# A change to a kernel

A Trainium2 kernel in Tile for eight cores. Each change is traced through the code before it is run; then its result is given, and at the end why.

## The inputs

From the reference program:

~~~python
kernel_name = 'mk_recurrent_d2_jaxref_r4_41cfc6'
~~~

The reference program's inputs, by name, type and shape, before any split over the cores:

~~~text
L0_attn_x: bfloat16 [4, 1024, 256]
L0_attn_qkv_w: bfloat16 [256, 768]
L0_attn_qkv_b: bfloat16 [768]
L0_attn_proj_w: bfloat16 [256, 256]
L0_attn_proj_b: bfloat16 [256]
L0_attn_rel_bias: bfloat16 [127, 16]
L0_ffn_w_router: bfloat16 [256, 32]
L0_ffn_w_gate: bfloat16 [32, 256, 256]
L0_ffn_w_up: bfloat16 [32, 256, 256]
L0_ffn_w_down: bfloat16 [32, 256, 256]
L1_attn_Wq: bfloat16 [256, 256]
L1_attn_bq: bfloat16 [256]
L1_attn_Wk: bfloat16 [256, 256]
L1_attn_bk: bfloat16 [256]
L1_attn_Wv: bfloat16 [256, 256]
L1_attn_bv: bfloat16 [256]
L1_ffn_Wg: bfloat16 [256, 8]
L1_ffn_bg: bfloat16 [8]
L1_ffn_W1: bfloat16 [8, 256, 1024]
L1_ffn_b1: bfloat16 [8, 1024]
L1_ffn_W2: bfloat16 [8, 1024, 256]
L1_ffn_b2: bfloat16 [8, 256]
~~~

## The kernel

This version passes the check below. Parts that the changes do not touch are left out, as marked.

~~~python
from contextlib import ExitStack
import numpy as np
import ml_dtypes
import concourse.bass as bass
import concourse.tile as tile
from concourse import mybir
from concourse.replica_groups import get_dma_mask_from_physical, logical_to_physical_core_id
F32 = mybir.dt.float32
BF = mybir.dt.bfloat16
U32 = mybir.dt.uint32
AF = mybir.ActivationFunctionType
OP = mybir.AluOpType
AX = mybir.AxisListType
GROUPS = [list(range(8))]
NB = 129
def input_shard_spec():
    ax = ("core_a", "core_b", "hbm")
    return {
        "L0_attn_x": (("core_a", "core_b"), "hbm", None),
        "L0_ffn_w_gate": (ax, None, None),
        "L0_ffn_w_up": (ax, None, None),
        "L0_ffn_w_down": (ax, None, None),
    }
def _consts():
    bf = ml_dtypes.bfloat16
    p = np.arange(128)
    ident = np.eye(128)
    ustrict = (p[:, None] < p[None, :]).astype(np.float64)
    uincl = (p[:, None] <= p[None, :]).astype(np.float64)
    nlow = -(p[:, None] >= p[None, :]).astype(np.float64)
    ones = np.ones((128, 128))
    seg = np.tile((np.arange(128) % 32 != 0)[None, :], (128, 1))
    iorow = np.repeat(np.arange(192)[None, :], 128, 0)
    ca = np.concatenate([ident, ones, iorow], 1).astype(bf)
    seg8 = np.tile((np.arange(64) % 8 != 0)[None, :], (128, 1))
    cb = np.concatenate([ustrict, uincl, nlow, seg, seg8], 1).astype(bf)
# ... lines 37 to 50 left out
    iota32 = np.tile(1.0 * ex, (128, 1))
    B1 = np.tile(1024.0 * e4 + 128 * core, (128, 1))
    B2 = np.tile(4096.0 + 32 * e4 - 128 - 1024 * e4, (128, 1))
    coef = np.tile(128.0 - 32 * np.arange(4), (128, 1))
    col = np.tile(np.arange(32.0), (128, 1))
    pp = p[:, None].astype(np.float64)
    mh = np.tile(np.array([-0.5] * 4 + [0.5, -1.0, 0, 0]), (128, 1))
# ... lines 58 to 60 left out
    cval = np.tile((np.arange(8) // 2)[None, :], (128, 1))
# ... lines 62 to 73 left out
    def __init__(self, tc, engine):
        self._tc, self._engine = tc, engine
    def __getattr__(self, name):
        fn = getattr(self._engine, name)
        return lambda *a, **k: self._tc.keep_in_program_order(fn(*a, **k))
def kernel(tc, ins, outs):
    nc = tc.nc
    V, S, G, PE = (_InOrder(tc, e) for e in (nc.vector, nc.scalar, nc.gpsimd, nc.tensor))
    SP = nc.sync
# ... lines 83 to 90 left out
    x2_d = nc.dram_tensor("x2_d", [4, 128, 256], BF)
    hsel_d = nc.inline_tensor(hsel_np, name="hsel")
    y_all = nc.dram_tensor("y_all", [5, 8, 128, 256], BF)
    x_all = nc.dram_tensor("x_all", [128, 8, 1024], BF)
# ... lines 95 to 99 left out
    ):
        pb = l0ps.enter_context(tc.psum_pool(name="pb", bufs=2))
        def T(name, shape, dt=F32, tag=None):
            return sb.tile(shape, dt, name=name, tag=tag or name)
        def P1(shape=(128, 512), dt=F32):
            return pg.tile(list(shape), dt, name="pg1", tag="pg1")
        def P2(shape=(128, 1024), dt=F32):
            return pb.tile(list(shape), dt, name="pb1", tag="pb1")
        def AG(dst, src, pattern, stream, sizes=None):
            with tc.collective(replica_groups=GROUPS, shared_outs=[dst], sems=1, stream=stream) as cc:
                (recv,) = cc.sems
                inc = cc.remote_dma_broadcast_einops(dst, src, remote_sem=recv, repeat=pattern)
                cc.wait_inc(recv, inc, acquire=[dst])
# ... lines 113 to 135 left out
        def hold(inst, after, why):
            tc.add_manual_dep(
                inst.ins, after.ins.name, mybir.DependencyInfo(mybir.DependencyClass.Sync, mybir.DependencyReason.DATA), reason=why
            )
# ... lines 140 to 147 left out
        whr = T("whr", [128, 3, 2, 256], BF)
        bhr = T("bhr", [3, 256], BF)
        wg1 = T("wg1", [128, 2, 8], BF)
        bg1 = T("bg1", [1, 8], BF)
        b1r = T("b1r", [64, 128], BF)
        b2r = T("b2r", [8, 256], BF)
        it512 = T("it512", [128, 512], mybir.dt.int16)
# ... lines 155 to 157 left out
        def load_l0(after, which):
            for t, n in which:
                if n in ("gate", "up", "down"):
                    i = SP.dma_start(out=t[:].rearrange("p e k f -> p (e k) f"), in_=ins["L0_ffn_w_" + n][:, :, :].rearrange("e (k p) f -> p (e k) f", p=128))
                elif n == "w":
                    i = SP.dma_start(out=t[:], in_=ins["L0_attn_proj_w"][:, :].rearrange("(k p) e -> p k e", p=128))
                else:
                    i = SP.dma_start(out=t[:], in_=ins["L0_attn_proj_b"][:].unsqueeze(0))
                hold(i, after, "behind the routing exchange")
        def loads(after, items, depth):
            chain = [after] * depth
            for o, i in items:
                d = SP.dma_start(out=o, in_=i)
                hold(d, chain[-depth], "a few loads in flight")
                chain.append(d)
        def w12_(es):
            r = []
            for e in es:
                r.append((W1[:, e], ins["L1_ffn_W1"][e].rearrange("(k p) f -> p k f", p=128)))
                r.append((W2[:, e], ins["L1_ffn_W2"][e].rearrange("(t p) d -> p t d", p=128)))
            return r
        def load_l1(after):
            items = [(cf[:], cf_d[:, :])]
            items += [(whr[:, i], ins["L1_attn_W" + n][:, :].rearrange("(k p) d -> p k d", p=128)) for i, n in enumerate("qkv")]
            items.append((wg1[:], ins["L1_ffn_Wg"][:, :].rearrange("(k p) e -> p k e", p=128)))
            items.append((it512[:], it_d[:, :]))
            items += [(bhr[i : i + 1, :], ins["L1_attn_b" + n][:].unsqueeze(0)) for i, n in enumerate("qkv")]
            items.append((b1r[:], ins["L1_ffn_b1"][:, :].rearrange("e (t p) -> (e t) p", p=128)))
            items.append((bg1[:], ins["L1_ffn_bg"][:].unsqueeze(0)))
            items.append((b2r[:], ins["L1_ffn_b2"][:, :]))
            loads(after, items, 6)
        ident, ones, iorow, io192 = ca[:, 0:128], ca[:, 128:256], ca[:, 256:384], ca[:, 256:448]
        ustr, uinc, nlow, seg = (cb[:, 128 * i : 128 * i + 128] for i in range(4))
        iota32, B1, B2 = cs[:, 0:32], cs[:, 32:64], cs[:, 64:96]
# ... lines 192 to 194 left out
        myexp, prior, carsel = pc[:, 0:4], pc[:, 4:12], pc[:, 12:20]
        mm, tp = PE.matmul, PE.transpose
        vB = T("vB", [128, 8, 8, 2, 17], BF)
        G.memset(vB[:], 0.0)
# ... lines 199 to 203 left out
        G.tensor_copy(out=bias[:], in_=relT[:, ::-1, :].rearrange("q j h -> q h j"))
        i2 = T("i2", [64, 2, 64], BF)
        for w in range(2):
            G.tensor_copy(out=i2[:, w, :], in_=ident[0:64, 0:64])
        def transpose_all(src, nm, tag=None):
            dst = T(nm, [128, 2, 512], BF, tag=tag)
            for k in range(2):
                pt = P1((128, 1024), BF)
                for c in range(4):
                    tp(out=pt[:, c * 128 : c * 128 + 128], in_=src[:, c, k * 128 : k * 128 + 128], identity=ident)
                (S.copy if k else V.tensor_copy)(out=dst[:, k, :], in_=pt[:, 0:512])
            return dst
        junk = T("junk", [128, 512], BF)
# ... lines 217 to 220 left out
        def spin(n):
            jt = P1()
            for _ in range(n):
                mm(jt[:], junk[:, 0:128], junk[:], start=True, stop=True)
        spin(3)
        S.activation(out=warm[:], in_=one512[:, 0:1], func=AF.Sqrt)
# ... lines 227 to 238 left out
        V.tensor_copy(out=whl[:, :, 0, :], in_=wcn[:])
        V.tensor_tensor(out=whl[:, :, 1, :], in0=wcn[:], in1=whl[:, :, 0, :], op=OP.subtract)
        xT = T("xT", [128, 2, 512], BF)
        for k in range(2):
            pt = P1((128, 1024), BF)
            for c in range(4):
                tp(out=pt[:, c * 128 : c * 128 + 128], in_=x_sb[:, c, k * 128 : k * 128 + 128], identity=ident)
            (V.tensor_copy if k == 0 else S.copy)(out=xT[:, k, :], in_=pt[:, 0:512])
        iox = T("iox", [128, 128, 32], BF)
        def fill_iox(q):
            S.copy(out=iox[:, :, 8 * q : 8 * q + 8], in_=iorow.unsqueeze(2).to_broadcast([128, 128, 8]))
        fill_iox(0)
        for c in range(2, 4):
# ... lines 252 to 268 left out
        V.tensor_copy(out=pay[:], in_=ix8[:, :, 0])
        ev = T("ev", [128, 8, 4])
        spin(3)
        with tc.collective(replica_groups=GROUPS, shared_outs=[ev[:]], sems=1, stream="idx") as cc:
# ... lines 273 to 276 left out
            fill_iox(2)
            V.reciprocal(out=rs1[:], in_=rs1[:])
            xn = T("xn", [128, 4, 256], BF)
            for c in range(4):
                xn_last = V.tensor_scalar(xn[:, c, :], x_sb[:, c, :], mv1[:, c, 0:1], rs1[:, c : c + 1], OP.subtract, OP.mult)
            load_l0(xn_last, ((wg, "gate"), (wu, "up")))
            B432 = [128, 4, 32]
            oh = T("oh", B432, BF)
# ... lines 285 to 291 left out
        with tc.collective(replica_groups=GROUPS, shared_outs=[x_all[:, :, :]], sems=1, stream="xall") as cc:
# ... lines 293 to 295 left out
            pt = P1((128, 1024), BF)
            tp(out=pt[:, 0:6], in_=bq6[:], identity=ident[0:6, 0:6])
            V.tensor_scalar(bcol[:, 0:2], pt[:, 0:2], 0.25, None, OP.mult)
            V.tensor_copy(out=bcol[:, 2:6], in_=pt[:, 2:6])
# ... lines 300 to 306 left out
            def qk(m, o):
                pp_ = P1()
                cc_ = slice(o + m * 128, o + m * 128 + 128)
                for k in range(2):
                    mm(pp_[:], wqkv[:, k, cc_], xnT[:, k, :], start=(k == 0), stop=(k == 1))
                if o == 0:
                    S.activation(out=qT[:, m, :], in_=pp_[:], func=AF.Identity, scale=0.25, bias=bcol[:, m : m + 1])
                else:
                    S.activation(out=kT[:, m, :], in_=pp_[:], func=AF.Identity, bias=bcol[:, 2 + m : 3 + m])
            def kmask(engine, m, hs):
                ks = kT[:, m, :].rearrange("p (w k) -> p w k", w=8)
                for h in hs:
                    if engine is S:
                        S.activation(out=kM[:, m, :, h, :], in_=ks, func=AF.Copy, scale=hmask[:, h : h + 1])
                    else:
                        engine.tensor_scalar(kM[:, m, :, h, :], ks, hmask[:, h : h + 1], None, OP.mult)
# ... lines 323 to 325 left out
            MB = T("MB", [128, 2, 4, 32], BF)
            M = T("M", E3, BF)
# ... lines 328 to 341 left out
            pg3 = posg[:, 0:128].rearrange("p (e j) -> p e j", e=4)
            V.scalar_tensor_tensor(out=MB[:, 0], in0=pg3, scalar=160.0, in1=M[:], op0=OP.is_lt, op1=OP.mult)
            V.scalar_tensor_tensor(out=MB[:, 1], in0=pg3, scalar=128.0, in1=MB[:, 0], op0=OP.is_ge, op1=OP.mult)
            R2 = T("R2", E3)
# ... lines 346 to 352 left out
            RH = T("RH", [128, 2, 2, 4, 32], BF)
# ... lines 354 to 370 left out
            pay2 = T("pay2", [128, 32])
            S.copy(out=pay2[:], in_=posp[:, 128:160])
            lposp = T("lposp", B432)
            S.copy(out=lposp[:], in_=posp[:, 0:128].rearrange("p (c e) -> p c e", c=4))
            spin(3)
            kmask(V, 0, (0, 1, 2))
# ... lines 377 to 414 left out
        def v_proj(wq):
            pp_ = P1()
            for w in range(4):
                ww = 4 * wq + w
                for h2 in range(2):
                    o_ = pp_[64 * h2 : 64 * h2 + 64, w * 128 : w * 128 + 128]
                    for k in range(2):
                        mm(o_, xnT[:, k, 64 * ww : 64 * ww + 64], wv4[:, k, h2], start=(k == 0), stop=(k == 1))
            for h2 in range(2):
                ps = slice(64 * h2, 64 * h2 + 64)
                S.copy(out=vB[ps, 4 * wq : 4 * wq + 4, :, h2, 0:16], in_=pp_[ps, :].rearrange("p (w a d) -> p w a d", w=4, a=8))
        bpp = T("bpp", [1, 256], BF)
        sO = T("sO", [128, 4, 256], BF)
        aoT = T("aoT", [128, 2, 512], BF)
        aob = T("aob", [128, 4, 256], BF)
# ... lines 430 to 437 left out
                for w2 in range(2):
                    w = 2 * pr + w2
                    mm(
                        sl[64 * w2 : 64 * w2 + 64, :],
                        qT[:, m, 64 * w : 64 * w + 64],
                        kM[:, m, w].rearrange("p h k -> p (h k)"),
                        start=True,
                        stop=False,
                    )
                mm(sl, i2[:].rearrange("p a b -> p (a b)"), bias[:, 8 * m : 8 * m + 8, :].rearrange("p h k -> p (h k)"), start=False, stop=True)
            if reduce:
                a_smx(pr)
        def a_smx(pr):
            sp = at[pr]["sp"]
            smx = wk.tile([128, 16], BF, name="smx", tag="smx")
            with nc.allow_low_precision("softmax is invariant to the shift; bf16 max"):
                V.tensor_reduce(out=smx[:], in_=sp[:].rearrange("p (h k) -> p h k", h=16), axis=AX.X, op=OP.max, negate=True)
            at[pr]["smx"] = smx
        def a_max(pr):
            sp, smx = at[pr]["sp"], at[pr]["smx"]
            ptm = P1((128, 1024), BF)
            tp(out=ptm[0:16, 0:128], in_=smx[:], identity=ident)
            mT = wk.tile([16, 128], BF, name="mT", tag="mT")
            V.tensor_copy(out=mT[:], in_=ptm[0:16, 0:128])
            at[pr]["mT"] = mT
        def a_exp(pr):
            sp, mT = at[pr]["sp"], at[pr]["mT"]
            for m in range(2):
                mm(sp[:, 512 * m : 512 * m + 512], mT[:], hsel[:, 512 * m : 512 * m + 512], start=False, stop=True, skip_group_check=True)
            pe_ = wk.tile([128, 1024], BF, name="pe_", tag="pe_")
            S.activation(out=pe_[:], in_=sp[:], func=AF.Exp)
            at[pr]["pe"] = pe_
        def a_tr(pr, on_act=False):
            pe_ = at[pr]["pe"]
            pt = P1((128, 1024), BF)
            for hp in range(8):
                tp(out=pt[:, hp * 128 : hp * 128 + 128], in_=pe_[:, hp * 128 : hp * 128 + 128], identity=ident)
            pT = wk.tile([128, 1024], BF, name="pT", tag="pT")
            (S.copy if on_act else V.tensor_copy)(out=pT[:], in_=pt[:])
            at[pr]["pT"] = pT
        def a_av(pr):
            pT = at[pr]["pT"]
            op_ = P1()
            for w2 in range(2):
                w = 2 * pr + w2
                for hp in range(8):
                    mm(
                        op_[64 * w2 : 64 * w2 + 64, hp * 34 : hp * 34 + 34],
                        pT[:, hp * 128 + 64 * w2 : hp * 128 + 64 * w2 + 64],
                        vB[:, w, hp].rearrange("p a b -> p (a b)"),
                        start=True,
                        stop=True,
                    )
            o3 = op_[:, 0:272].rearrange("p (h d) -> p h d", h=16)
            rc = wk.tile([128, 16], F32, name="rc", tag="rc")
            V.reciprocal(out=rc[:], in_=o3[:, :, 16])
            V.tensor_tensor(
                out=aob[:, pr, :].rearrange("p (h d) -> p h d", h=16),
                in0=o3[:, :, 0:16],
                in1=rc[:].unsqueeze(2).to_broadcast([128, 16, 16]),
                op=OP.mult,
            )
        def a_aoT(pr):
            pt2 = P1((128, 1024), BF)
            for k in range(2):
                tp(out=pt2[:, k * 128 : k * 128 + 128], in_=aob[:, pr, k * 128 : k * 128 + 128], identity=ident)
            S.copy(out=aoT[:, :, pr * 128 : pr * 128 + 128], in_=pt2[:, 0:256].rearrange("p (k n) -> p k n", k=2))
        def a_out(pr):
            pp_ = P1()
            for k in range(2):
                mm(pp_[:, 0:256], aoT[:, k, pr * 128 : pr * 128 + 128], wp[:, k, :], start=(k == 0), stop=False)
            mm(pp_[:, 0:256], one512[:, 0:128], bpp[:], start=False, stop=True)
            S.mul(out=sO[:, pr, :], in_=pp_[:, 0:256], mul=0.5)
        WF = T("WF", [128, 3, 2, 258], BF)
        bF = T("bF", [128, 3, 258], BF)
        bhT = T("bhT", [128, 2, 3], BF)
        def wfreq(i):
            for m in range(2):
                pp_ = P1()
                for k in range(2):
                    mm(pp_[:, 0:258], whr[:, i, k, m * 128 : m * 128 + 128], fwd[:, k, :], start=(k == 0), stop=(k == 1))
                S.copy(out=WF[:, i, m, :], in_=pp_[:, 0:258])
            pp_ = P1()
            for k in range(2):
                mm(pp_[:, 0:258], bhT[:, k, i : i + 1].to_broadcast([128, 128]), fwd[:, k, :], start=(k == 0), stop=(k == 1))
            S.activation(out=bF[:, i, :], in_=pp_[:, 0:258], func=AF.Copy, scale=1.0 / 128)
        xgT = T("xgT", [128, 2, 4, 160], BF)
        y_sb = T("y_sb", [128, 5, 256], BF)
        hx = T("hx", [128, 4, 2, 160], BF)
        def x_tr(t, on_act=False):
            cp = S.copy if on_act else V.tensor_copy
            pt = P1((128, 1024), BF)
            for k in range(2):
                tp(out=pt[:, k * 128 : k * 128 + 128], in_=xg[:, t, k * 128 : k * 128 + 128], identity=ident)
            if t == 4:
                cp(out=xgT[:, :, :, 128:160], in_=pt[:, 0:256].rearrange("p (k e n) -> p k e n", k=2, e=4))
            else:
                cp(out=xgT[:, :, t, 0:128], in_=pt[:, 0:256].rearrange("p (k n) -> p k n", k=2))
        fu = {}
        def f_up(e, gate_now=True):
            for f in range(2):
                gu2 = P1()
                gp, up = gu2[:, 0:160], gu2[:, 160:320]
                for w, pp_ in ((wg, gp), (wu, up)):
                    for k in range(2):
                        mm(pp_, w[:, e, k, f * 128 : f * 128 + 128], xgT[:, k, e, :], start=(k == 0), stop=(k == 1))
                th = wk.tile([128, 160], F32, name="th", tag="th")
                S.activation(out=th[:], in_=gp, func=AF.Tanh, scale=0.5)
                fu[e, f] = gp, up, th
            if gate_now:
                f_gate(e)
        def f_gate(e):
            for f in range(2):
                gp, up, th = fu[e, f]
                gu = wk.tile([128, 160], F32, name="gu", tag="gu")
                V.scalar_tensor_tensor(out=gu[:], in0=th[:], scalar=1.0, in1=gp, op0=OP.add, op1=OP.mult)
                V.scalar_tensor_tensor(out=hx[:, e, f, :], in0=gu[:], scalar=0.5, in1=up, op0=OP.mult, op1=OP.mult)
        def f_down(e):
            yp = P1()
            for f in range(2):
                mm(yp[:, 0:256], hx[:, e, f, 0:128], wd[:, e, f, :], start=(f == 0), stop=(f == 1))
            S.copy(out=y_sb[:, e, :], in_=yp[:, 0:256])
        gpos = T("gpos", [128, 4])
        hidx = T("hidx", [128, 4], U32)
        hp = T("hp", [128, 4])
        hr = T("hr", [128, 4])
        pbm = T("pbm", [128, 32, 8])
        G.tensor_tensor(
            out=pbm[:], in0=ecnt[:].rearrange("p r e -> p e r"), in1=prior.unsqueeze(1).to_broadcast([128, 32, 8]), op=OP.mult
        )
        for n in (4, 2, 1):
            G.tensor_tensor(out=pbm[:, :, 0:n], in0=pbm[:, :, 0:n], in1=pbm[:, :, n : 2 * n], op=OP.add)
        G.tensor_tensor(out=lposp[:], in0=lposp[:], in1=pbm[:, :, 0].unsqueeze(1).to_broadcast(B432), op=OP.add)
        def land():
            V.tensor_tensor(out=tmp[:], in0=oh[:], in1=lposp[:], op=OP.mult)
            V.tensor_reduce(out=gpos[:], in_=tmp[:], axis=AX.X, op=OP.add)
            V.tensor_scalar(hp[:], gpos[:], 159.0, None, OP.min)
            V.scalar_tensor_tensor(out=hr[:], in0=hp[:], scalar=128.0, in1=b2s[:], op0=OP.is_ge, op1=OP.mult)
            V.tensor_tensor(out=b1s[:], in0=hp[:], in1=b1s[:], op=OP.add)
            V.tensor_tensor(out=hidx[:], in0=hr[:], in1=b1s[:], op=OP.add)
        v_proj(0)
        a_scores(0, between=5)
        a_scores(1, False)
        lm = T("lm", B432)
        V.tensor_tensor(out=lm[:], in0=lg, in1=mx8[:, :, 0:1].to_broadcast(B432), op=OP.subtract)
        a_max(0)
        x_tr(4, True)
        x_tr(0, True)
        a_smx(1)
        a_exp(0)
        x_tr(1)
        f_up(0, False)
        spin(2)
        x_tr(2, True)
        f_gate(0)
        a_max(1)
        f_up(1)
        x_tr(3, True)
        f_up(2)
        f_down(0)
        f_up(3)
        f_down(1)
        a_exp(1)
        a_tr(0)
        land()
        f_down(2)
        f_down(3)
        yo = P1()
        for f in range(2):
            for e in range(4):
                mm(yo[32 * e : 32 * e + 32, 0:256], hx[:, e, f, 128:160], wd[:, e, f, :], start=(f == 0), stop=(f == 1))
        ylast = S.copy(out=y_sb[:, 4, :], in_=yo[:, 0:256])
        loads(ylast, w12_((0, 1))[1:], 1)
        ydst = [y_all[t, :, :, :] for t in range(5)]
        with tc.collective(replica_groups=GROUPS, shared_outs=ydst, sems=1, stream="y") as cc:
            (recv,) = cc.sems
            inc = 0
            for t in range(5):
                inc += cc.remote_dma_broadcast_einops(ydst[t], y_sb[:, t, :], remote_sem=recv, repeat="R p f -> S R p f")
            a_scores(2)
            zs = T("zs", [128, 4])
            for c in range(4):
                S.activation(out=lm[:, c, :], in_=lm[:, c, :], func=AF.Exp, scale=rs1[:, c : c + 1], accum_out=zs[:, c : c + 1])
            v_proj(1)
            a_scores(3, False)
            a_max(2)
            a_smx(3)
            a_exp(2)
            a_tr(1)
            pp_ = P1()
            for k in range(2):
                mm(pp_[0:1, 0:256], bvc[:, k : k + 1], wp[:, k, :], start=(k == 0), stop=(k == 1))
            V.tensor_tensor(out=bpp[:], in0=pp_[0:1, 0:256], in1=bp[:], op=OP.add)
            a_max(3)
            a_av(0)
            a_tr(2, True)
            a_exp(3)
            a_av(1)
            a_aoT(0)
            a_av(2)
            a_tr(3)
            a_aoT(1)
            a_out(0)
            a_aoT(2)
            a_out(1)
            a_av(3)
            gate = T("gate", [128, 4])
            V.reciprocal(out=gate[:], in_=zs[:])
            ge = T("ge", [128, 4])
            V.scalar_tensor_tensor(out=ge[:], in0=gpos[:], scalar=160.0, in1=gate[:], op0=OP.is_lt, op1=OP.mult)
            a_out(2)
            a_aoT(3)
            a_out(3)
            pt = P1((128, 1024), BF)
            for k in range(2):
                tp(out=pt[:, 4 * k : 4 * k + 3], in_=bhr[:, k * 128 : k * 128 + 128], identity=ident[0:3, 0:3])
            bh_ps = pt
            b1T = T("b1T", [128, 64])
            pt = P1((128, 1024), BF)
            tp(out=pt[:, 0:64], in_=b1r[:], identity=ident[0:64, 0:64])
            b1_ps = pt
            cc.wait_inc(recv, inc, acquire=ydst)
        yt = T("yt", [128, 4, 256], BF, tag="relT")
        yrows = y_all[:, :, :, :].rearrange("t r p d -> (t r p) d")
        for c in range(4):
            ygat = G.indirect_dma_start(
                out=yt[:, c, :], out_offset=None, in_=yrows, in_offset=bass.IndirectOffsetOnAxis(ap=hidx[:, c : c + 1], axis=0)
            )
        loads(ygat, w12_((2, 3, 4)), 3)
        x2 = T("x2", [128, 4, 256], tag="wg")
        xn2 = T("xn2", [128, 4, 256], BF, tag="qT")
        x2T = T("x2T", [128, 2, 512], BF, tag="kT")
        bst = T("bst", [128, 4, 6])
        mv2 = T("mv2", [128, 4, 2])
        rs2 = T("rs2", [128, 4])
        r4 = T("r4", [128, 4, 256], tag="OHs")
        u2 = T("u2", [128, 4, 256], tag="wu")
        th2 = T("th2", [128, 4, 256], tag="wd")
        def x2_a(c):
            r = r4[:, c, :]
            V.scalar_tensor_tensor(out=r, in0=yt[:, c, :], scalar=ge[:, c : c + 1], in1=xn[:, c, :], op0=OP.mult, op1=OP.add)
            S.activation(out=th2[:, c, :], in_=r, func=AF.Tanh, scale=0.5)
            G.tensor_tensor(out=u2[:, c, :], in0=r, in1=sO[:, c, :], op=OP.mult)
        def x2_b(cs):
            for c in cs:
                V.scalar_tensor_tensor(out=u2[:, c, :], in0=th2[:, c, :], scalar=1.0, in1=u2[:, c, :], op0=OP.add, op1=OP.mult)
            for c in cs:
                V.tensor_tensor(out=x2[:, c, :], in0=u2[:, c, :], in1=x_sb[:, c, :], op=OP.add)
            for c in cs:
                V.bn_stats(out=bst[:, c, :], in_=x2[:, c, :])
            for c in cs:
                V.bn_aggr(out=mv2[:, c, :], in_=bst[:, c, :])
            cc_ = slice(cs[0], cs[-1] + 1)
            G.tensor_scalar(rs2[:, cc_], mv2[:, cc_, 1], 1e-5, None, OP.add)
            G.tensor_tensor(out=rs2[:, cc_], in0=rs2[:, cc_], in1=mh[:, 0 : len(cs)], op=OP.pow)
        def x2_c(c):
            cc_ = slice(c, c + 1)
            V.tensor_scalar(xn2[:, c, :], x2[:, c, :], mv2[:, cc_, 0], rs2[:, cc_], OP.subtract, OP.mult)
            pt = P1((128, 1024), BF)
            for k in range(2):
                tp(out=pt[:, k * 128 : k * 128 + 128], in_=xn2[:, c, k * 128 : k * 128 + 128], identity=ident)
            return S.copy(out=x2T[:, :, c * 128 : c * 128 + 128], in_=pt[:, 0:256].rearrange("p (k n) -> p k n", k=2))
        for c in range(4):
            x2_a(c)
        S.copy(out=bhT[:], in_=bh_ps[:, 0:8].rearrange("p (k n) -> p k n", k=2)[:, :, 0:3])
        S.copy(out=b1T[:], in_=b1_ps[:, 0:64])
        wfreq(0)
        x2_b((0, 1))
        x2_b((2, 3))
        wfreq(1)
        spin(4)
        x2_c(0)
        x2_c(1)
        xrow = [nc.scalar.dma_start(out=x2_d[0:2, :, :].rearrange("c p d -> p c d"), in_=xn2[:, 0:2, :])]
        wfreq(2)
        spin(4)
        x2_c(2)
        x2_last = x2_c(3)
        xrow.append(nc.scalar.dma_start(out=x2_d[2:4, :, :].rearrange("c p d -> p c d"), in_=xn2[:, 2:4, :]))
        loads(x2_last, w12_((5,)), 3)
        f = T("f", [128, 4, 3, 2, NB], BF, tag="vB")
        hr_ = T("hr_", [128, 4, 5, NB], tag="kM")
        mag, raw = hr_[:, :, 0:3, :], hr_[:, :, 3:5, :]
        xk = T("xk", [128, 4, 2, NB], BF, tag="aob")
        sqs = {1: T("sq1", [128, 3, 2, NB], F32, tag="wu"), 2: T("sq2", [128, 3, 2, NB], F32, tag="wd")}
        s1 = T("s1", [128, 4, 256], BF, tag="wd")
        def cmul(dst, a, b, conj):
            ta = wk.tile([128, 2, NB], F32, name="ta", tag="th")
            tb = wk.tile([128, 2, NB], F32, name="tb", tag="gu")
            V.tensor_tensor(out=ta[:], in0=a, in1=b, op=OP.mult)
            V.tensor_tensor(out=tb[:, 0, :], in0=a[:, 0, :], in1=b[:, 1, :], op=OP.mult)
            V.tensor_tensor(out=tb[:, 1, :], in0=a[:, 1, :], in1=b[:, 0, :], op=OP.mult)
            V.tensor_tensor(out=dst[:, 0, :], in0=ta[:, 0, :], in1=ta[:, 1, :], op=OP.add if conj else OP.subtract)
            V.tensor_tensor(out=dst[:, 1, :], in0=tb[:, 1, :], in1=tb[:, 0, :], op=OP.subtract if conj else OP.add)
        xk2 = lambda c: xk[:, c].rearrange("p a n -> p (a n)")
        def freq(c, i):
            pp_ = P1()
            for k in range(2):
                mm(pp_[:, 0:258], x2T[:, k, c * 128 : c * 128 + 128], WF[:, i, k, :], start=(k == 0), stop=False)
            mm(pp_[:, 0:258], ones, bF[:, i, :], start=False, stop=True)
            S.copy(out=f[:, c, i].rearrange("p a n -> p (a n)"), in_=pp_[:, 0:258])
            if c in (1, 2):
                S.activation(out=sqs[c][:, i].rearrange("p a n -> p (a n)"), in_=pp_[:, 0:258], func=AF.Square)
        def square(c, engine):
            sqs[c] = wk.tile([128, 3, 2, NB], F32, name="sq", tag="pe_")
            engine.tensor_tensor(out=sqs[c][:], in0=f[:, c], in1=f[:, c], op=OP.mult)
        def power(c):
            if c not in sqs:
                square(c, V)
            sq = sqs[c]
            V.tensor_tensor(out=mag[:, c], in0=sq[:, :, 0, :], in1=sq[:, :, 1, :], op=OP.add)
        def pairs(c):
            cmul(raw[:, c], f[:, c, 1], f[:, c, 2], False)
        def roots():
            mflat = mag[:].rearrange("p c b n -> p c (b n)")
            hold(S.activation(out=mflat, in_=mflat, func=AF.Sqrt), over, "after the conditional pass")
        def units(c):
            V.tensor_scalar(mag[:, c, 0:2, :], mag[:, c, 0:2, :], 1e-8, None, OP.add)
            V.scalar_tensor_tensor(out=mag[:, c, 1, :], in0=mag[:, c, 2, :], scalar=1e-8, in1=mag[:, c, 1, :], op0=OP.add, op1=OP.mult)
            V.reciprocal(out=mag[:, c, 1, :], in_=mag[:, c, 1, :])
            V.tensor_tensor(out=xk[:, c], in0=raw[:, c], in1=mag[:, c, 1, :].unsqueeze(1).to_broadcast([128, 2, NB]), op=OP.mult)
        def units_q(c):
            V.reciprocal(out=mag[:, c, 0, :], in_=mag[:, c, 0, :])
        tall = T("tall", [128, 8, 2])
        cd = T("cd", [128, 2, 2, 128], BF)
        def carry():
            totp = P1()
            for b in range(2):
                for c in range(4):
                    mm(totp[:, b : b + 1], xk2(c)[:, 128 * b : 128 * b + 128], ones[:, 0:1], start=(c == 0), stop=(c == 3))
            tot = T("tot", [128, 2])
            V.tensor_copy(out=tot[:], in_=totp[:, 0:2])
            AG(tall[:], tot[:], "R p f -> S p R f", "car")
        def carry_in():
            cm = T("cm", [128, 8, 2])
            G.tensor_tensor(out=cm[:], in0=tall[:], in1=carsel.unsqueeze(2).to_broadcast([128, 8, 2]), op=OP.mult)
            car = T("car", [128, 2])
            V.tensor_reduce(out=car[:], in_=cm[:].rearrange("p r b -> p b r"), axis=AX.X, op=OP.add)
            carh = T("carh", [128, 2], BF)
            carl = T("carl", [128, 2])
            V.tensor_copy(out=carh[:], in_=car[:])
            carf = T("carf", [128, 2])
            V.tensor_copy(out=carf[:], in_=carh[:])
            V.tensor_tensor(out=carl[:], in0=car[:], in1=carf[:], op=OP.subtract)
            for b in range(2):
                G.tensor_scalar(cd[:, b, 0, :], ident, carf[:, b : b + 1], None, OP.mult)
                G.tensor_scalar(cd[:, b, 1, :], ident, carl[:, b : b + 1], None, OP.mult)
        ob = {}
        def unbind_a(c):
            cp = P1()
            mm(cp[:, 0:258], uinc, xk2(c), start=True, stop=False)
            for c2 in range(c):
                mm(cp[:, 0:258], ones, xk2(c2), start=False, stop=False)
            for b in range(2):
                for a in range(2):
                    mm(cp[:, 128 * b : 128 * b + 128], ones, cd[:, b, a, :], start=False, stop=(a == 1 and b == 1))
            o_ = wk.tile([128, 2, NB], BF, name="o_", tag="o_")
            oc = wk.tile([128, 2, NB], F32, name="oc", tag="r")
            cmul(oc[:], cp[:, 0:258].rearrange("p (a n) -> p a n", a=2), f[:, c, 0], True)
            V.tensor_tensor(out=o_[:], in0=oc[:], in1=mag[:, c, 0, :].unsqueeze(1).to_broadcast([128, 2, NB]), op=OP.mult)
            ob[c] = o_
        def unbind_b(c):
            of = ob[c][:].rearrange("p a n -> p (a n)")
            pt2 = P1((128, 1024), BF)
            for k in range(2):
                tp(out=pt2[:, k * 128 : k * 128 + 128], in_=of[:, k * 128 : k * 128 + 128], identity=ident)
            oT = wk.tile([128, 2, 128], BF, name="oT", tag="oT")
            V.tensor_copy(out=oT[:], in_=pt2[:, 0:256].rearrange("p (k n) -> p k n", k=2))
            ob[c] = oT
        def unbind_c(c):
            oT = ob[c]
            pp_ = P1()
            for k in range(2):
                mm(pp_[:, 0:256], oT[:, k, :], inv[:, k, :], start=(k == 0), stop=(k == 1))
            V.tensor_scalar(s1[:, c, :], pp_[:, 0:256], 0.5, None, OP.mult)
        glp = P1()
        gl = glp[:, 0:32].rearrange("p (c e) -> p c e", c=4)
        for c in range(4):
            for k in range(2):
                mm(gl[:, c, :], x2T[:, k, c * 128 : c * 128 + 128], wg1[:, k, :], start=(k == 0), stop=False)
            mm(gl[:, c, :], one512[:, 0:128], bg1[:], start=False, stop=True)
        l0ps.close()
        pa = l0ps.enter_context(tc.psum_pool(name="pa", bufs=1))
        B48 = [128, 4, 8]
        l1 = T("l1", B48)
        V.tensor_copy(out=l1[:], in_=gl)
        m8 = T("m8", B48)
        i8 = T("i8", B48, U32)
        for c in range(4):
            V.max(out=m8[:, c, :], in_=l1[:, c, :])
        for c in range(4):
            V.max_index(out=i8[:, c, :], in_max=m8[:, c, :], in_values=l1[:, c, :])
        pe1 = T("pe1", B48)
        V.tensor_tensor(out=pe1[:], in0=m8[:], in1=m8[:, :, 0:1].to_broadcast(B48), op=OP.subtract)
        S.activation(out=pe1[:], in_=pe1[:], func=AF.Exp)
        for i in range(3):
            freq(0, i)
        for i in range(3):
            freq(1, i)
        z1 = T("z1", [128, 4])
        V.tensor_reduce(out=z1[:], in_=pe1[:], axis=AX.X, op=OP.add)
        if2 = T("if2", [128, 4, 2])
        V.tensor_copy(out=if2[:], in_=i8[:, :, 0:2])
        den = T("den", [128, 4])
        V.tensor_scalar(den[:], pe1[:, :, 1], 1.0, None, OP.add)
        V.scalar_tensor_tensor(out=den[:], in0=z1[:], scalar=1e-8, in1=den[:], op0=OP.mult, op1=OP.add)
        V.reciprocal(out=den[:], in_=den[:])
        w12 = T("w12", [128, 4, 2])
        V.tensor_tensor(out=w12[:], in0=pe1[:, :, 0:2], in1=den[:].unsqueeze(2).to_broadcast([128, 4, 2]), op=OP.mult)
        E8 = [128, 8, 8]
        ifj = if2[:].rearrange("p c k -> p (c k)")
        M2 = T("M2", E8, BF)
        V.tensor_tensor(
            out=M2[:], in0=ifj.unsqueeze(1).to_broadcast(E8), in1=iota32[:, 0:8].unsqueeze(2).to_broadcast(E8), op=OP.is_equal
        )
        M2f = M2[:].rearrange("p e j -> p (e j)")
        sc2 = T("sc2", [128, 64], BF)
        V.tensor_tensor_scan(out=sc2[:], data0=seg8, data1=M2f, initial=0.0, op0=OP.mult, op1=OP.add)
        wj = w12[:].rearrange("p c k -> p (c k)")
        wh = T("wh", [128, 8], BF)
        wl = T("wl", [128, 8])
        V.tensor_copy(out=wh[:], in_=wj)
        V.tensor_tensor(out=wl[:], in0=wj, in1=wh[:], op=OP.subtract)
        RH2 = T("RH2", [128, 4, 8, 8], BF)
        V.tensor_tensor(out=RH2[:, 0], in0=M2[:], in1=cval.unsqueeze(1).to_broadcast(E8), op=OP.mult)
        G.tensor_scalar(RH2[:, 1], M2[:], p1v, None, OP.mult)
        ok = [T("ok0", B48), T("ok1", B48)]
        for k in range(2):
            hot = M2[:].rearrange("p e (c k) -> p k c e", k=2)[:, k]
            G.tensor_tensor(out=ok[k][:], in0=hot, in1=w12[:, :, k : k + 1].to_broadcast(B48), op=OP.mult)
        cwb = T("cwb", B48, BF)
        G.tensor_tensor(out=cwb[:], in0=ok[0][:], in1=ok[1][:], op=OP.add)
        square(0, G)
        V.tensor_tensor(out=RH2[:, 2], in0=M2[:], in1=wh[:].unsqueeze(1).to_broadcast(E8), op=OP.mult)
        V.tensor_tensor(out=RH2[:, 3], in0=M2[:], in1=wl[:].unsqueeze(1).to_broadcast(E8), op=OP.mult)
        posq = P1()
        mm(posq[:, 0:64], nlow, M2f, start=True, stop=False)
        mm(posq[:, 0:64], ones, sc2[:], start=False, stop=True)
        pm = T("pm", E8)
        V.scalar_tensor_tensor(
            out=pm[:], in0=posq[:, 0:64].rearrange("p (e j) -> p e j", e=8), scalar=255.0, in1=M2[:], op0=OP.min, op1=OP.mult
        )
        row2 = T("row2", [128, 8])
        V.tensor_reduce(out=row2[:], in_=pm[:].rearrange("p e j -> p j e"), axis=AX.X, op=OP.add)
        lostb = T("lostb", [128, 8], BF)
        V.tensor_scalar(lostb[:], row2[:], 192.0, None, OP.is_ge)
        cwo = T("cwo", B48)
        lostk = lostb[:].rearrange("p (c k) -> p c k", c=4)
        for k in range(2):
            G.tensor_tensor(out=ok[k][:], in0=ok[k][:], in1=lostk[:, :, k : k + 1].to_broadcast(B48), op=OP.mult)
        G.tensor_tensor(out=cwo[:], in0=ok[0][:], in1=ok[1][:], op=OP.add)
        OH2 = T("OH2", [128, 8, 192], BF, tag="OHs")
        for j in range(8):
            V.tensor_scalar(OH2[:, j, :], io192, row2[:, j : j + 1], None, OP.is_equal)
        for i in range(3):
            freq(2, i)
        freq(3, 0)
        nlp = P1()
        mm(nlp[0:1, 0:8], ones[:, 0:1], lostb[:], start=True, stop=True)
        nlost = T("nlost", [1, 1], mybir.dt.int32)
        with nc.allow_low_precision("a count"):
            V.tensor_reduce(out=nlost[:], in_=nlp[0:1, 0:8], axis=AX.X, op=OP.add)
        slp = P1()
        RJ = lambda j: RH2[:].rearrange("p q e j -> p (q e) j")[:, :, j]
        for j in range(8):
            mm(slp[:, 0:32], OH2[:, j, 0:128], RJ(j), start=(j == 0), stop=(j == 7))
        for j in range(8):
            for h in range(2):
                mm(slp[64 * h : 64 * h + 64, 32:64], OH2[:, j, 128:192], RJ(j), start=(j == 0), stop=(j == 7))
        sl = T("sl", [128, 2, 4, 8])
        V.tensor_copy(out=sl[:].rearrange("p a q e -> p (a q e)"), in_=slp[:, 0:64])
        tv = T("tv", [128, 12])
        ws = T("ws", [128, 12])
        V.scalar_tensor_tensor(out=tv[:, 0:8], in0=sl[:, 0, 0], scalar=128.0, in1=sl[:, 0, 1], op0=OP.mult, op1=OP.add)
# ... lines 912 to 930 left out
        PT = [PTt[0][:, i] for i in range(4)] + [PTt[1 + i // 2][:, i % 2] for i in range(8)]
        PT = {t: PT[n] for n, t in enumerate(order)}
        def place(t):
            V.tensor_scalar(PT[t], it512[:], tv[:, t : t + 1], None, OP.is_equal)
# ... lines 935 to 937 left out
        pt = P1((128, 1024), BF)
        for c in range(4):
            tp(out=pt[0:8, c * 128 : c * 128 + 128], in_=cwb[:, c, :], identity=ident)
        S.copy(out=cwT[:], in_=pt[0:8, 0:512])
        acc = pa.tile([128, 1024], F32, name="acc", tag="acc")
        for b in range(2):
# ... lines 944 to 947 left out
        def g_tr(t):
            pt = P1((128, 1024), BF)
            for k in range(2):
                tp(out=pt[:, k * 128 : k * 128 + 128], in_=xg2[:, t, k * 128 : k * 128 + 128], identity=ident)
            if t < 8:
                V.tensor_copy(out=x2g[:, :, t, 0:128], in_=pt[:, 0:256].rearrange("p (k n) -> p k n", k=2))
            else:
                e = 2 * (t - 8)
                V.tensor_copy(out=x2g[:, :, e : e + 2, 128:192], in_=pt[:, 0:256].rearrange("p (k e n) -> p k e n", k=2, e=2))
        def up(e):
            hTs[e] = T("hT", [128, 8, 192], BF, tag=("wqkv", "whr")[e % 2])
            for q in range(4):
                pp_ = P1()
                for f2 in range(2):
                    ft = 2 * q + f2
                    for k in range(2):
                        mm(pp_[:, 192 * f2 : 192 * f2 + 192], W1[:, e, k, ft * 128 : ft * 128 + 128], x2g[:, k, e, :], start=(k == 0), stop=(k == 1))
                for f2 in range(2):
                    ft = 2 * q + f2
                    S.activation(out=hTs[e][:, ft, :], in_=pp_[:, 192 * f2 : 192 * f2 + 192], func=AF.Gelu_apprx_tanh, bias=b1T[:, e * 8 + ft : e * 8 + ft + 1])
        def evac(t, yp, on_dve=False):
            y_ = wk.tile([128, 256], BF, name="y2", tag=("y2", "y2", "y2t")[t // 4])
            if on_dve:
                V.tensor_scalar(y_[:], yp, ws[:, t : t + 1], None, OP.mult)
            else:
                S.activation(out=y_[:], in_=yp, func=AF.Copy, scale=ws[:, t : t + 1])
            yb[t] = y_
        def down(e, on_dve=False):
            yA = py.tile([128, 256], F32, name="yA", tag="yA")
            for ft in range(8):
                mm(yA[:], hTs[e][:, ft, 0:128], W2[:, e, ft, :], start=(ft == 0), stop=(ft == 7))
            evac(e, yA[:], on_dve)
        def tails(b, on_dve=False):
            yB = py.tile([128, 256], F32, name="yB", tag="yB")
            for ft in range(8):
                for h in range(2):
                    e = 2 * b + h
                    mm(yB[64 * h : 64 * h + 64, :], hTs[e][:, ft, 128:192], W2[:, e, ft, :], start=(ft == 0), stop=(ft == 7))
            evac(8 + b, yB[:], on_dve)
        def combine(t, last=False):
            for c in range(4):
                mm(ac(c), PT[t][:, c * 128 : c * 128 + 128], yb[t][:], start=False, stop=False)
        def overflow():
            ET = mybir.EngineType
            n = nc.values_load(nlost[0:1, 0:1], engines=(ET.PE, ET.Activation), min_val=0, max_val=1024)
            with tc.If(n > 0):
                for e in range(8):
                    for c in range(4):
                        hO = T("hO", [128, 8, 128], BF, tag="whr")
                        y_ = T("yO", [128, 256], BF, tag="wqkv")[:]
                        for q in range(2):
# ... lines 999 to 1003 left out
                            for f4 in range(4):
                                ft = 4 * q + f4
                                S.activation(out=hO[:, ft, :], in_=pp_[:, 128 * f4 : 128 * f4 + 128], func=AF.Gelu_apprx_tanh, bias=b1T[:, e * 8 + ft : e * 8 + ft + 1])
                        yo = P1()
                        for ft in range(8):
                            mm(yo[:, 0:256], hO[:, ft, :], W2[:, e, ft, :], start=(ft == 0), stop=(ft == 7))
                        last = S.activation(out=y_, in_=yo[:, 0:256], func=AF.Copy, scale=cwo[:, c, e : e + 1])
                        mm(ac(c), ident, y_, start=False, stop=False)
            return last
        py = l0ps.enter_context(tc.psum_pool(name="py", bufs=1))
        tiles = lambda b: (2 * b, 8 + b, 2 * b + 1)
        over = overflow()
        hold(S.activation(out=warm[:], in_=one512[:, 0:1], func=AF.Sqrt), over, "after the conditional pass")
# ... lines 1017 to 1024 left out
        V.tensor_tensor(out=ws[:, 0:8], in0=sl[:, 0, 2], in1=sl[:, 0, 3], op=OP.add)
# ... lines 1026 to 1080 left out
        for c in range(4):
            th3 = wk.tile([128, 256], F32, name="th2", tag="th2")
            S.activation(out=th3[:], in_=ac(c), func=AF.Tanh, scale=0.5)
            u = wk.tile([128, 256], F32, name="u", tag="gu")
            S.copy(out=u[:], in_=ac(c))
            r = wk.tile([128, 256], BF, name="r3", tag="r")
            V.scalar_tensor_tensor(out=r[:], in0=th3[:], scalar=1.0, in1=u[:], op0=OP.add, op1=OP.mult)
# ... lines 1088 to 1092 left out
        with tc.collective(replica_groups=GROUPS, shared_outs=odst, sems=4, stream="out") as cc:
            POOL = [mybir.EngineType.Pool]
            def rank0(arm):
                return logical_to_physical_core_id(arm.logical - arm.logical % 8, arm.node_id_4)
            def mask(arm, r):
                mine = logical_to_physical_core_id(arm.logical - arm.logical % 8 + r, arm.node_id_4)
                return get_dma_mask_from_physical(mine, rank0(arm))
# ... lines 1100 to 1116 left out
~~~

## The check

Each version is built for the chip and then run in the instruction-level simulator with its race detector on. The run must end, and the outputs must be finite and agree with the reference within bounds. A version can fail by a data race, a semaphore race, a deadlock, NaN or inf, wrong values, a read of memory that it has not written, or a refusal by the build. The simulator fills memory that was never written with NaN and refuses most reads of bytes that still belong to an earlier tile. Tile gives a tile its slot at its first write; tiles of one tag take their slots in the order in which the code first writes them, while other ready work may be reordered; a deadlock over slots is found when the kernel is built.

## Change 1, to the kernel above

~~~diff
--- before.py
+++ after.py
@@ -635,27 +635,6 @@
             a_av(1)
             a_aoT(0)
             a_av(2)
-            a_tr(3)
-            a_aoT(1)
-            a_out(0)
-            a_aoT(2)
-            a_out(1)
-            a_av(3)
-            gate = T("gate", [128, 4])
-            V.reciprocal(out=gate[:], in_=zs[:])
-            ge = T("ge", [128, 4])
-            V.scalar_tensor_tensor(out=ge[:], in0=gpos[:], scalar=160.0, in1=gate[:], op0=OP.is_lt, op1=OP.mult)
-            a_out(2)
-            a_aoT(3)
-            a_out(3)
-            pt = P1((128, 1024), BF)
-            for k in range(2):
-                tp(out=pt[:, 4 * k : 4 * k + 3], in_=bhr[:, k * 128 : k * 128 + 128], identity=ident[0:3, 0:3])
-            bh_ps = pt
-            b1T = T("b1T", [128, 64])
-            pt = P1((128, 1024), BF)
-            tp(out=pt[:, 0:64], in_=b1r[:], identity=ident[0:64, 0:64])
-            b1_ps = pt
             cc.wait_inc(recv, inc, acquire=ydst)
         yt = T("yt", [128, 4, 256], BF, tag="relT")
         yrows = y_all[:, :, :, :].rearrange("t r p d -> (t r p) d")
@@ -677,7 +656,8 @@
             r = r4[:, c, :]
             V.scalar_tensor_tensor(out=r, in0=yt[:, c, :], scalar=ge[:, c : c + 1], in1=xn[:, c, :], op0=OP.mult, op1=OP.add)
             S.activation(out=th2[:, c, :], in_=r, func=AF.Tanh, scale=0.5)
-            G.tensor_tensor(out=u2[:, c, :], in0=r, in1=sO[:, c, :], op=OP.mult)
+        def x2_u(c):
+            G.tensor_tensor(out=u2[:, c, :], in0=r4[:, c, :], in1=sO[:, c, :], op=OP.mult)
         def x2_b(cs):
             for c in cs:
                 V.scalar_tensor_tensor(out=u2[:, c, :], in0=th2[:, c, :], scalar=1.0, in1=u2[:, c, :], op0=OP.add, op1=OP.mult)
@@ -697,12 +677,37 @@
             for k in range(2):
                 tp(out=pt[:, k * 128 : k * 128 + 128], in_=xn2[:, c, k * 128 : k * 128 + 128], identity=ident)
             return S.copy(out=x2T[:, :, c * 128 : c * 128 + 128], in_=pt[:, 0:256].rearrange("p (k n) -> p k n", k=2))
-        for c in range(4):
-            x2_a(c)
-        S.copy(out=bhT[:], in_=bh_ps[:, 0:8].rearrange("p (k n) -> p k n", k=2)[:, :, 0:3])
-        S.copy(out=b1T[:], in_=b1_ps[:, 0:64])
+        gate = T("gate", [128, 4])
+        V.reciprocal(out=gate[:], in_=zs[:])
+        ge = T("ge", [128, 4])
+        V.scalar_tensor_tensor(out=ge[:], in0=gpos[:], scalar=160.0, in1=gate[:], op0=OP.is_lt, op1=OP.mult)
+        a_tr(3)
+        a_aoT(1)
+        a_out(0)
+        a_aoT(2)
+        x2_a(0)
+        x2_u(0)
+        x2_a(1)
+        a_out(1)
+        x2_u(1)
+        a_av(3)
+        a_out(2)
+        x2_a(2)
+        x2_u(2)
+        a_aoT(3)
+        x2_b((0, 1))
+        x2_a(3)
+        a_out(3)
+        x2_u(3)
+        pt = P1((128, 1024), BF)
+        for k in range(2):
+            tp(out=pt[:, 4 * k : 4 * k + 3], in_=bhr[:, k * 128 : k * 128 + 128], identity=ident[0:3, 0:3])
+        S.copy(out=bhT[:], in_=pt[:, 0:8].rearrange("p (k n) -> p k n", k=2)[:, :, 0:3])
+        b1T = T("b1T", [128, 64])
+        pt = P1((128, 1024), BF)
+        tp(out=pt[:, 0:64], in_=b1r[:], identity=ident[0:64, 0:64])
+        S.copy(out=b1T[:], in_=pt[:, 0:64])
         wfreq(0)
-        x2_b((0, 1))
         x2_b((2, 3))
         wfreq(1)
         spin(4)
~~~

### Trace

1. Hunks in diff order.
 - Hunk 1 removes the tail of the "y" collective body: `a_tr(3)`, `a_aoT(1..3)`, `a_out(0..3)`, `a_av(3)`, gate/ge, and the two P1 tiles `bh_ps` and `b1_ps`. `cc.wait_inc(recv, inc, acquire=ydst)` now follows `a_av(2)`.
 - Hunk 2 splits the Pool product out of `x2_a` as `x2_u(c)`, which touches u2 (tag wu), r4 (tag OHs) and sO.
 - Hunk 3 re-adds everything after the gather, mixed with `x2_a`, `x2_u` and `x2_b((0, 1))`. The copies into bhT and b1T now follow their transposes directly, and the later `x2_b((0, 1))` is gone.

2. Does every removed call come back exactly once? Removed: tr(3); aoT 1, 2, 3; out 0, 1, 2, 3; av(3); gate, ge; two transposes. Re-added: tr(3), aoT(1), out(0), aoT(2), out(1), av(3), out(2), aoT(3), out(3), gate, ge, both transposes. `x2_a`, `x2_u` each run for c = 0, 1, 2, 3. `x2_b((0, 1))` and `x2_b((2, 3))` each run once. Nothing is lost or doubled.

3. Are sO rows written before `x2_u` reads them? `a_out(pr)` writes `sO[:, pr, :]`. The order is out(0) then u(0); out(1) then u(1); out(2) then u(2); out(3) then u(3). r4 row c comes from `x2_a(c)`, always earlier. Tile records a read-after-write from ACT (sO) and DVE (r4) to the Pool read. No read precedes its write.

4. The attention chain. `a_av(pr)` writes aob[:, pr], `a_aoT(pr)` reads it, and `a_out(pr)` reads aoT columns pr*128.
 - pr=0: av(0), aoT(0) were earlier, in the collective; then out(0).
 - pr=1: av(1) earlier, aoT(1), out(1).
 - pr=2: av(2) earlier, aoT(2), out(2).
 - pr=3: `a_exp(3)` earlier sets at[3]["pe"], then tr(3), av(3), aoT(3), out(3).
 bpp is written in the collective before any `a_out`. The chain holds for all four.

5. gate and ge. zs is written by ACT `accum_out` in the collective, gpos by `land()` before it. `ge` is computed before `x2_a(0)`, and the Python names exist when the function is called. Closed by `V.scalar_tensor_tensor(out=ge[:], ...)` standing ahead of `x2_a(0)`.

6. `x2_b((0, 1))` now runs before `x2_a(3)` and `x2_u(3)`. It reads th2, u2 rows 0 and 1 (written by x2_a(0), x2_a(1), x2_u(0), x2_u(1)), x_sb, and writes u2 (in place), x2, bst, mv2, rs2 for columns 0 to 1. Rows 2 and 3 get the same in the later call, after u(2) and u(3). `x2_c(0)` and `x2_c(1)` come after both. Values are those of the previous order.

7. Can in-order engines form a cycle? `_InOrder` pins each queue.
 - PE: tr3, aoT1, out0, aoT2, out1, av3, out2, aoT3, out3, bh, b1, wfreq(0).
 - ACT: copy aoT1, mul 0, copy aoT2, tanh 0, tanh 1, mul 1, mul 2, tanh 2, copy aoT3, tanh 3, mul 3, copy bhT, copy b1T.
 - DVE: gate, ge, copy pT, r(0), r(1), av3 pair, r(2), x2_b(0,1), r(3), then x2_b(2,3).
 - Pool: four gathers, u0, u1, u2, rs2 (0,1), u3, rs2 (2,3).
 tanh 0 waits on r(0), which waits on the gather only. mul 1 stands behind tanh 1, so P1 of out1 is held until the gather lands; av3 may wait for that slot, and DVE's av3 pair waits with it, but tanh 1 needs only r(1), which is ahead of av3 on DVE. x2_b(0,1) waits on u1, which waits on mul 1, which needs nothing behind x2_b. copy aoT3 needs av3, ahead of x2_b on DVE. rs2 (0,1) stands ahead of u3 and needs mv2, which DVE forms in x2_b(0,1) before r(3). All edges point backward in the code, so no wait returns on itself.

8. Could the cross-core exchange hang, with work now after the wait? The sends read y_sb and were issued at the head of the body; their increments need no moved instruction. The gather needs hidx from `land()` and y_all from the wait. `loads(ygat, ...)` depends only on the gather, and W1 and W2 already take earlier loads. A core reaching the wait earlier depends only on its peers' sends, which precede their own waits.

9. PSUM slots. Previously `bh_ps` and `b1_ps` stayed live over `x2_a`; now each is read by ACT directly after its transposes, so pressure on pg1 falls. The pool's bufs is on a left-out line, but every P1 in the new order has its only readers before any later P1 that depends on it. `wfreq(0)` reads bhT, written by `S.copy(out=bhT[:], ...)` just before.

10. Unwritten PSUM columns: the transposes fill columns 0:3 and 4:7, and the copy takes `[:, :, 0:3]` of two groups of four, so columns 3 and 7 are not read. Starts 0 and 4 in BF are 4-byte aligned; the Trainium skill's PSUM page says that a 2-byte transpose with an odd count zeroes the half-word after the last element, and that falls in columns 3 and 7. No harm. The b1 copy reads 0:64, all written from the 64-row b1r.

11. Tag reuse. u2 follows wu, th2 follows wd and x2 follows wg; the last reads of wu, wd, wg are in f_up, f_down and the `yo` matmuls, before the collective. r4 reuses OHs, as before. xn2 (tag qT) and x2T (kT) are first written in `x2_c`, after the last `a_scores`. f (tag vB) is first written in `freq`, after av(3) on PE, and xk (tag aob) after aoT(3). pT, rc and pe_ of wk keep their first-write order. Each tag's order is unchanged.

12. Operand legality. `x2_u` is Pool with r4 and sO, both SBUF, so the rule that GpSimd cannot touch PSUM is kept. PSUM readers are ACT and DVE only, as the same calls were. Could a PE write meet an ACT read of the same bank? P1 tiles are separate, and Tile orders any reuse of a slot.

13. Weighing. The riskiest new access is `x2_u(1)` reading sO row 1 so soon after `a_out(1)`; `S.mul(out=sO[:, pr, :], ...)` precedes it and Tile draws the edge. The second is `x2_b((0, 1))` ahead of `x2_a(3)`, closed by its own rows. The left-out pool sizes remain a small uncertainty. The forecast is a pass.

Verdict before the run: it passes the check (chance of passing: 92 in 100).

### Result

The version passed the check.

## Why change 1 passed

A near version read memory that it had not written, or went out of bounds:

~~~text
concourse.bass_interp.WorkerFailure: Worker process crashed during simulation: 1 (exit code 1), 2 (exit code 1), 4 (exit code 1), 5 (exit code 1), 6 (exit code 1), 7 (exit code 1), 8 (exit code 1)
Worker 1 raised RuntimeError: Attempt to read data for sbuf tensor sO_442 (id: 77) accessed memory that's uninitialized
(The other workers' errors are in this exception's `raised`, and on stderr.)
~~~

From that version to this one:

~~~diff
--- before.py
+++ after.py
@@ -657,5 +657,6 @@
             V.scalar_tensor_tensor(out=r, in0=yt[:, c, :], scalar=ge[:, c : c + 1], in1=xn[:, c, :], op0=OP.mult, op1=OP.add)
             S.activation(out=th2[:, c, :], in_=r, func=AF.Tanh, scale=0.5)
-            G.tensor_tensor(out=u2[:, c, :], in0=r, in1=sO[:, c, :], op=OP.mult)
+        def x2_u(c):
+            G.tensor_tensor(out=u2[:, c, :], in0=r4[:, c, :], in1=sO[:, c, :], op=OP.mult)
         def x2_b(cs):
             for c in cs:
@@ -686,13 +687,17 @@
         a_aoT(2)
         x2_a(0)
+        x2_u(0)
         x2_a(1)
         a_out(1)
+        x2_u(1)
         a_av(3)
         a_out(2)
         x2_a(2)
+        x2_u(2)
         a_aoT(3)
         x2_b((0, 1))
+        x2_a(3)
         a_out(3)
-        x2_a(3)
+        x2_u(3)
         pt = P1((128, 1024), BF)
         for k in range(2):
~~~

The easiest place to break is the Pool product that reads `sO[:, c, :]`, because `sO` is filled row by row by `S.mul(out=sO[:, pr, :], ...)` inside `a_out(pr)`, now interleaved with the products.

In the near version that product sat inside `x2_a(c)`. Its order was `x2_a(0)`, `x2_a(1)`, `a_out(1)`, so the product for row 1 was written in the code before the only writer of row 1. Tile orders a read after writes already traced; a later write cannot feed it. The message says `sO_442` "accessed memory that's uninitialized". It names no row. From the code, row 1 is the only one read early: `a_out(0)` precedes `x2_a(0)`, `a_out(2)` precedes `x2_a(2)`, and `a_out(3)` preceded `x2_a(3)`.

This version moves the product into `x2_u(c)` and places `x2_u(1)` after `a_out(1)`. `x2_a(1)` keeps only the `r4` and `th2` writes, which need no `sO`. `x2_u(3)` likewise follows `a_out(3)`, so `x2_a(3)` may stand ahead of it. `x2_b((0, 1))` comes after both `x2_u(0)` and `x2_u(1)`, and `x2_b((2, 3))` after the other two. The deciding rule, that a row must be written earlier in the code than it is read, follows from the code and is confirmed by the message.

On a chip. No chip run of this version is shown, and a pass in the simulator leaves that open.

The trace in hindsight. The forecast was right. Step 3 decided it: out(c) before u(c) for all four rows, and step 13 named `x2_u(1)`, the access whose early form failed.

Step 7, "which waits on the gather only": `r(0)` also reads `ge` and `xn`; both are written earlier, so the no-cycle result stands.

Step 8, "depends only on the gather": `w12_((2, 3, 4))` gives 6 loads at depth 3, so 3 are held on `ygat` and 3 on an earlier load. "A core reaching the wait": `cc.wait_inc` executes nothing by default; later uses of `ydst` wait.

Step 9's slot argument rests on a left-out pool size; the pass settles that doubt for the build and simulator.

To carry over. When a helper that reads a buffer row by row is interleaved with the calls that write those rows, check for each index that the writer call stands before the reader in the code, and split the helper if only part of it needs the row.
